# A change to a kernel

A Trainium2 kernel in Tile for eight cores. Each change is traced through the code before it is run; then its result is given, and at the end why.

## The inputs

From the reference program:

~~~python
kernel_name = 'mk_decoder_postln_d1_seqx_r4_31ab53'
~~~

The reference program's inputs, by name, type and shape, before any split over the cores:

~~~text
x: bfloat16 [4, 512, 512]
ctx_2048: bfloat16 [4, 512, 512]
L0_attn_ln_g: bfloat16 [512]
L0_attn_ln_b: bfloat16 [512]
L0_attn_Wq: bfloat16 [512, 512]
L0_attn_bq: bfloat16 [512]
L0_attn_Wk: bfloat16 [512, 512]
L0_attn_bk: bfloat16 [512]
L0_attn_Wv: bfloat16 [512, 512]
L0_attn_bv: bfloat16 [512]
L0_attn_Wo: bfloat16 [512, 512]
L0_attn_bo: bfloat16 [512]
L0_ffn_router_weight: bfloat16 [512, 64]
L0_ffn_gate_proj: bfloat16 [64, 512, 192]
L0_ffn_up_proj: bfloat16 [64, 512, 192]
L0_ffn_down_proj: bfloat16 [64, 192, 512]
~~~

## The kernel

This version passes the check below. Parts that the changes do not touch are left out, as marked.

~~~python
import numpy as np
import concourse.bass as bass
import concourse.tile as tile
from concourse import mybir
BF = mybir.dt.bfloat16
F16 = mybir.dt.float16
F32 = mybir.dt.float32
I32 = mybir.dt.int32
U32 = mybir.dt.uint32
ALU = mybir.AluOpType
AF = mybir.ActivationFunctionType
AX = mybir.AxisListType.X
GROUPS = [list(range(8))]
NEG = -1.0e9
SCALE = 1.0 / float(np.sqrt(32.0))
def input_shard_spec():
    b = ("core_a", "core_b")
    e = ("core_a", "core_b", "hbm")
    return {
        "x": (b, None, None),
        "ctx_2048": (b, None, None),
        "L0_ffn_gate_proj": (e, None, None),
        "L0_ffn_up_proj": (e, None, None),
        "L0_ffn_down_proj": (e, None, None),
    }
def _consts():
# ... lines 27 to 32 left out
    iotas = np.tile(np.repeat(np.arange(16.0), 8), 16)[None, :].repeat(128, 0)
# ... lines 34 to 44 left out
    trash = np.tile(2049.0 + p[:, None] + 128.0 * np.arange(2)[None, :], (1, 8))
    return cb.astype(np.float32), ch.astype(np.float32), trash.astype(np.float32)
def kernel(tc, ins, outs):
    nc = tc.nc
# ... lines 49 to 54 left out
    for c in range(8):
        aux[c, 1, :, 0:128] = NEG if c % 2 == 0 else 0.0
        aux[c, 2, :, 128:256] = 0.0 if c % 2 == 0 else NEG
    import ml_dtypes
    cb_d = nc.inline_tensor(cb_np, name="cst_b")
# ... lines 60 to 63 left out
    with contextlib.ExitStack() as es:
        W = es.enter_context(tc.sbuf_pool(name="w", bufs=1))
        wk = es.enter_context(tc.sbuf_pool(name="wk", bufs=2))
        es_at = contextlib.ExitStack()
        AT = es_at.enter_context(tc.sbuf_pool(name="at", bufs=1))
        ps = es.enter_context(tc.psum_pool(name="ps", bufs=1))
        def pa(name, shape=(128, 512), dt=F32):
            return ps.tile(list(shape), dt, tag="a", bufs=3, name=name)
        def pb(name):
            return ps.tile([128, 1024], F32, tag="b", bufs=2, name=name)
        om = ps.tile([128, 512], F32, tag="o", bufs=1, name="om")
        EV = mybir.EngineType
        es_m = contextlib.ExitStack()
# ... lines 77 to 79 left out
        wu = W.tile([128, 512], BF, name="wu")
        nc.vector.memset(wu[:], 0.0)
        half = W.tile([128, 4], F32, name="half")
# ... lines 83 to 87 left out
        xk = AT.tile([128, 4, 512], BF, name="xk")
        for i in range(4):
            xd = nc.sync.dma_start(out=xk[:, i, :], in_=ins["x"][0, bass.ds(blk[i], 128), :])
        id32 = W.tile([128, 128], F32, name="id32")
        nc.scalar.dma_start(out=id32[:], in_=cb_d[:, 0:128])
        gb = W.tile([128, 2, 4], BF, name="gb")
        nc.scalar.dma_start(out=gb[:, 0, :], in_=ins["L0_attn_ln_g"][:].rearrange("(p k) -> p k", k=4))
        nc.scalar.dma_start(out=gb[:, 1, :], in_=ins["L0_attn_ln_b"][:].rearrange("(p k) -> p k", k=4))
        def wload(name, eng, pat="(p k) n -> p k n"):
            t = AT.tile([128, 4, 512], BF, tag=name, name=name)
            kw = {"k": 4} if "(p k)" in pat else {"m": 4}
            eng.dma_start(out=t[:], in_=ins[name][:, :].rearrange(pat, **kw))
            return t
        st1 = AT.tile([128, 16, 768], BF, name="st1")
        st2 = AT.tile([128, 16, 768], BF, name="st2")
# ... lines 103 to 105 left out
        cb = W.tile([128, 512], BF, name="cb")
# ... lines 107 to 111 left out
        brow = AT.tile([12, 128], BF, name="brow")
        for i, n in enumerate(("bq", "bk", "bv")):
            nc.sync.dma_start(out=brow[4 * i:4 * i + 4, :], in_=ins["L0_attn_" + n][:].rearrange("(m p) -> m p", m=4))
        ctx = AT.tile([128, 4, 512], BF, name="ctx")
# ... lines 116 to 118 left out
        gbf = W.tile([128, 2, 4], F32, name="gbf")
        vh = AT.tile([128, 4, 16, 33], BF, name="vh")
        vl = AT.tile([128, 4, 16, 33], BF, name="vl")
        v2 = AT.tile([128, 4, 16, 33], BF, name="v2")
        pg = nc.dram_tensor("pg", [2304, 512], BF)
        xg = nc.dram_tensor("xg", [2048, 512], BF)
        def warm(n):
            for _ in range(n):
                nc.tensor.matmul(om[:, 392:512], wu[:, 0:128], wu[:, 0:120], start=True, stop=True)
        def ln_rs(mv):
            rs = wk.tile([128, 1], F32, tag="rs", bufs=8, name="rs")
            nc.gpsimd.tensor_scalar_add(rs[:], mv[:, 1:2], 1e-5)
            nc.gpsimd.tensor_tensor(rs[:], rs[:], half[:, 0:1], ALU.pow)
            return rs
        def ln_stats(y):
            st = wk.tile([128, 6], F32, tag="st", bufs=4, name="st")
            nc.vector.bn_stats(st[:], y)
            mv = wk.tile([128, 2], F32, tag="mv", bufs=8, name="mv")
            nc.vector.bn_aggr(mv[:], st[:])
            return mv, ln_rs(mv)
        def ln_apply(dst, y, mv, rs):
            nc.vector.tensor_scalar(dst, y, mv[:, 0:1], rs[:, 0:1], ALU.subtract, ALU.mult)
        warm(70)
        xn = AT.tile([128, 4, 512], F32, tag="A", name="xn")
        mv4 = wk.tile([128, 4, 2], F32, bufs=1, name="mv4")
        rs4 = wk.tile([128, 4], F32, bufs=1, name="rs4")
        nb4 = wk.tile([128, 4], F32, bufs=1, name="nb4")
        def stats4(i):
            st = wk.tile([128, 6], F32, tag="st", bufs=4, name="st")
            nc.vector.bn_stats(st[:], xk[:, i, :])
            nc.vector.bn_aggr(mv4[:, i, :], st[:])
        def rs_nb(i, n):
            r = rs4[:, i:i + n]
            nc.gpsimd.tensor_scalar_add(r, mv4[:, i:i + n, 1], 1e-5)
            nc.gpsimd.tensor_tensor(r, r, half[:, 0:n], ALU.pow)
        def nb_xn(i, n):
            nc.vector.scalar_tensor_tensor(nb4[:, i:i + n], mv4[:, i:i + n, 0], -1.0, rs4[:, i:i + n], ALU.mult, ALU.mult)
            for j in range(i, i + n):
                nc.scalar.activation(out=xn[:, j, :], in_=xk[:, j, :], func=AF.Identity, scale=rs4[:, j:j + 1], bias=nb4[:, j:j + 1])
# ... lines 158 to 168 left out
        xh = AT.tile([128, 4, 512], BF, tag="B", name="xh")
        xl = AT.tile([128, 4, 512], BF, tag="C", name="xl")
        for k in range(4):
# ... lines 172 to 176 left out
            if k:
                warm(2)
            nc.scalar.activation(out=xh[:, k, :], in_=tp[:], func=AF.Identity, scale=gbf[:, 0, k:k + 1])
            nc.vector.scalar_tensor_tensor(xl[:, k, :], tp[:], gbf[:, 0, k:k + 1], xh[:, k, :], ALU.mult, ALU.subtract)
        bps = pa("bps", [128, 12], BF)
        nc.tensor.transpose(bps[:], brow[:], ident[0:12, 0:12])
        bcol = W.tile([128, 12], F32, name="bcol")
        nc.vector.tensor_copy(bcol[:], bps[:])
        cbp = om[:, 0:12]
        def bias(i, w_):
            for m in range(4):
                for k in range(4):
                    nc.tensor.matmul(cbp[:, 4 * i + m:4 * i + m + 1], w_[:, k, 128 * m:128 * (m + 1)], gb[:, 1, k:k + 1], start=(k == 0), stop=(k == 3))
        bias(0, wq)
        bias(1, wkk)
        nc.vector.tensor_tensor(bcol[:, 0:8], bcol[:, 0:8], cbp[:, 0:8], ALU.add)
        wo = wload("L0_attn_Wo", nc.scalar, "(m p) n -> p m n")
        borow = AT.tile([1, 512], BF, name="borow")
        nc.scalar.dma_start(out=borow[:], in_=ins["L0_attn_bo"][:].rearrange("(o n) -> o n", o=1))
        wr = W.tile([128, 4, 64], BF, name="wr")
# ... lines 197 to 203 left out
        dn = [AT.tile([128, 4, 768], BF, tag=f"D{i}", name=f"dn{i}") for i in range(3)]
        def own(t, k):
            return t[:, k, :].rearrange("p (a o t) -> p a o t", a=2, o=2)[:, :, 0, :]
        st1v = st1[:].rearrange("p (m r) t -> p m r t", r=4)
        for mp in range(2):
            ms = slice(2 * mp, 2 * mp + 2)
            for m in (2 * mp, 2 * mp + 1):
                kp = pb("kp")
                cols = slice(128 * m, 128 * (m + 1))
                for k in range(4):
                    nc.tensor.matmul(kp[:, 0:512], wkk[:, k, cols], xh[:, k, :], start=(k == 0), stop=False)
                    nc.tensor.matmul(kp[:, 0:512], wkk[:, k, cols], xl[:, k, :], start=False, stop=(k == 3))
                for k in range(4):
                    qo = kp[:, 512:768].rearrange("p (a t) -> p a t", a=2)
                    nc.tensor.matmul(qo, wq[:, k, cols], own(xh, k), start=(k == 0), stop=False)
                    nc.tensor.matmul(qo, wq[:, k, cols], own(xl, k), start=False, stop=(k == 3))
                nc.scalar.activation(out=dn[0][:, m, 256:768], in_=kp[:, 0:512], func=AF.Identity, bias=bcol[:, 4 + m:5 + m])
                nc.vector.scalar_tensor_tensor(dn[1][:, m, 256:768], kp[:, 0:512], bcol[:, 4 + m:5 + m], dn[0][:, m, 256:768], ALU.add, ALU.subtract)
                nc.gpsimd.tensor_copy(dn[2][:, m, 256:768], dn[0][:, m, 256:768])
                nc.scalar.activation(out=dn[0][:, m, 0:256], in_=kp[:, 512:768], func=AF.Identity, bias=bcol[:, m:m + 1])
                nc.vector.scalar_tensor_tensor(dn[2][:, m, 0:256], kp[:, 512:768], bcol[:, m:m + 1], dn[0][:, m, 0:256], ALU.add, ALU.subtract)
                nc.gpsimd.tensor_copy(dn[1][:, m, 0:256], dn[0][:, m, 0:256])
            for b3 in range(3):
                for r in range(4):
                    eng = (nc.scalar if mp == 0 else nc.sync, nc.gpsimd, nc.sync)[b3]
                    eng.dma_start(out=st1v[32 * b3:32 * b3 + 32, ms, r, :], in_=dn[b3][32 * r:32 * r + 32, ms, :])
        cT = AT.tile([128, 4, 512], BF, tag="A", name="cT")
        st2v = st2[:].rearrange("p (m r) t -> p m r t", r=4)
        def ctxt(m):
            tp = pa("tpc", [128, 512], BF)
            for i in range(4):
                nc.tensor.transpose(tp[:, 128 * i:128 * (i + 1)], ctx[:, i, 128 * m:128 * (m + 1)], ident)
            nc.scalar.copy(cT[:, m, :], tp[:])
            if m == 3:
                for r in range(4):
                    for row in (0, 32):
                        nc.gpsimd.dma_start(out=st2v[row:row + 32, :, r, 256:768], in_=cT[32 * r:32 * r + 32, :, :])
        vps = {}
        def vproj(i, half_):
            if half_ == 0:
                vps[i] = pa("vp")
            vp = vps[i]
            for k in (0, 1) if half_ == 0 else (2, 3):
                nc.tensor.matmul(vp[:], xh[:, k, 128 * i:128 * (i + 1)], wv[:, k, :], start=(k == 0), stop=False)
                nc.tensor.matmul(vp[:], xl[:, k, 128 * i:128 * (i + 1)], wv[:, k, :], start=False, stop=(k == 3))
            if half_ == 1:
                vp3 = vp[:].rearrange("p (h d) -> p h d", h=16)
                nc.scalar.copy(vh[:, i, :, 0:32], vp3)
                nc.vector.tensor_tensor(vl[:, i, :, 0:32], vp3, vh[:, i, :, 0:32], ALU.subtract)
        def vbias():
            bias(2, wv)
            nc.vector.tensor_tensor(bcol[:, 8:12], bcol[:, 8:12], cbp[:, 8:12], ALU.add)
            for m in range(4):
                nc.vector.tensor_copy(bvr[:, 0, m, :], bcol[:, 8 + m:9 + m].to_broadcast([128, 128]))
                nc.vector.tensor_scalar(bvr[:, 1, m, :], bvr[:, 0, m, :], -1.0, bcol[:, 8 + m:9 + m], ALU.mult, ALU.add)
        nc.gpsimd.memset(v2[:, :, :, 32:33], 1.0)
        for i in range(4):
            nc.gpsimd.tensor_copy(v2[:, i, :, 0:32], ctx[:, i, :].rearrange("p (h d) -> p h d", h=16))
        gw = W.tile([128, 8, 4, 192], BF, name="gw")
        uw = W.tile([128, 8, 4, 192], BF, name="uw")
        d0 = W.tile([128, 8, 512], BF, name="d0")
        d1 = W.tile([128, 8, 512], BF, name="d1")
        gu1 = W.tile([128, 8, 4, 128], BF, name="gu1")
        ch = W.tile([128, 2336], F16, name="ch")
        trash = W.tile([128, 16], F32, name="trash")
        nc.gpsimd.dma_start(out=ch[:], in_=ch_d[:, :])
        nc.gpsimd.dma_start(out=trash[:], in_=tr_d[:, :])
        bvr = AT.tile([128, 2, 4, 128], BF, name="bvr")
        def g_load(q):
            e2 = slice(2 * q, 2 * q + 2)
            nc.sync.dma_start(out=gw[:, e2], in_=ins["L0_ffn_gate_proj"][e2, :, :].rearrange("e (p k) n -> p e k n", k=4))
            nc.gpsimd.tensor_copy(gu1[:, e2, :, 0:64], gw[:, e2, :, 128:192])
        def u_load(q):
            e2 = slice(2 * q, 2 * q + 2)
            nc.sync.dma_start(out=uw[:, e2], in_=ins["L0_ffn_up_proj"][e2, :, :].rearrange("e (p k) n -> p e k n", k=4))
            nc.gpsimd.tensor_copy(gu1[:, e2, :, 64:128], uw[:, e2, :, 128:192])
        def d_load(q):
            e4 = slice(4 * q, 4 * q + 4)
            nc.sync.dma_start(out=d0[:, e4], in_=ins["L0_ffn_down_proj"][e4, 0:128, :].rearrange("e p n -> p e n"))
            nc.sync.dma_start(out=d1[0:64, e4], in_=ins["L0_ffn_down_proj"][e4, 128:192, :].rearrange("e p n -> p e n"))
        def z_load(a, n):
            nc.sync.dma_start(out=pg[128 * a:128 * (a + n), :].rearrange("(a p) d -> p a d", p=128), in_=wu[:].unsqueeze(1).to_broadcast([128, n, 512]))
# ... lines 286 to 295 left out
        class Attention:
            def __init__(self, sx, r0, vs, post):
                self.sx, self.r0, self.vs, self.post = sx, r0, vs, post
                self.nm, self.P = {}, {}
            def q(self, hd, a):
                return self.sx[:, hd, 128 * a:128 * a + 128]
            def k(self, hd, lo, hi):
                return self.sx[:, hd, 256 + lo:256 + hi]
            def p1(self, a, u):
                g, c = u // 4, u % 4
                if c == 0:
                    self.nm[a, g] = wk.tile([128, 8 if a == 0 else 4], BF, tag=f"nm{a}", bufs=3, name="nm")
                xa = pa("s1")
                if a == 0:
                    for j in range(2):
                        hd = 2 * u + j
                        nc.tensor.matmul(xa[:, 256 * j:256 * j + 256], self.q(hd, 0), self.k(hd, 0, 256), start=True, stop=True)
                        nc.tensor.matmul(xa[:, 256 * j:256 * j + 128], ident, tri, start=False, stop=True, skip_group_check=True)
                    nc.vector.reduce_max(self.nm[a, g][:, 2 * c:2 * c + 2], xa[:].rearrange("p (j k) -> p j k", j=2), axis=AX, negate=True)
                else:
                    nc.tensor.matmul(xa[:], self.q(u, 1), self.k(u, 0, 512), start=True, stop=True)
                    nc.tensor.matmul(xa[:, 256:384], ident, tri, start=False, stop=True, skip_group_check=True)
                    nc.vector.reduce_max(self.nm[a, g][:, c:c + 1], xa[:], axis=AX, negate=True)
            def row(self, a, g):
                n = 8 if a == 0 else 4
                mt = om[0:n, 264:392]
                nc.tensor.matmul(mt, self.nm[a, g][:], ident, start=True, stop=True)
                mts = wk.tile([8, 128], BF, tag="mts", bufs=3, name="mts")
                nc.vector.tensor_copy(mts[0:n, :], mt)
                rd = nc.sync.dma_start(out=self.sx[self.r0:self.r0 + 1, n * g:n * g + n, 128 * a:128 * a + 128], in_=mts[0:n, :])
                with tc.issue_after(rd.ins):
                    paced.pop(0)()
            def s2(self, a, u):
                tt = pb("s2")
                nk = 2 if a == 0 else 4
                for j in range(8 // nk):
                    hd = 8 // nk * u + j
                    for kb in range(nk):
                        c0 = 128 * (nk * j + kb)
                        nc.tensor.matmul(tt[:, c0:c0 + 128], self.k(hd, 128 * kb, 128 * kb + 128), self.q(hd, a), start=True, stop=True)
                        if kb == 2 * a:
                            nc.tensor.matmul(tt[:, c0:c0 + 128], tri, ident, start=False, stop=True, skip_group_check=True)
                t = AT.tile([128, 1024], F16, tag="pT", bufs=5, name="pT")
                nc.scalar.activation(out=t[:], in_=tt[:], func=AF.Exp, scale=SCALE)
                self.P[a, u] = t
            def av(self, a, g):
                n, nk = (8, 2) if a == 0 else (4, 4)
                o0 = 0 if a == 0 else 132 * (g % 2)
                o = om[:, o0:o0 + 33 * n].rearrange("p (i d) -> p i d", i=n)
                for i in range(n):
                    src = self.P[a, 2 * g + 2 * i // n]
                    i2 = i % (n // 2)
                    c, tot = 0, nk * len(self.vs)
                    for kb in range(nk):
                        c0 = 128 * (nk * i2 + kb)
                        for v_ in self.vs:
                            nc.tensor.matmul(o[:, i, :], src[:, c0:c0 + 128], v_[:, kb, n * g + i, :], start=(c == 0), stop=(c == tot - 1))
                            c += 1
                rc = wk.tile([128, 8, 1], F32, tag="rc", bufs=2, name="rc")
                nc.vector.reciprocal(rc[:, 0:n], o[:, :, 32:33])
                aof = wk.tile([128, 256], F32, tag="aof", bufs=2, name="aof")
                nc.vector.tensor_tensor(aof[:, 0:32 * n].rearrange("p (i d) -> p i d", i=n), o[:, :, 0:32], rc[:, 0:n].to_broadcast([128, n, 32]), ALU.mult)
                self.post(a, g, aof[:, 0:32 * n])
        aoT = AT.tile([128, 4, 2, 2, 128], BF, tag="B", name="aoT")
        hls = {}
        def post1(a, g, aof):
            w_ = 256 if a == 0 else 128
            hl = wk.tile([128, 2, 256], BF, tag="hl", bufs=4, name="hl")
            nc.scalar.copy(hl[:, 0, 0:w_], aof)
            nc.vector.tensor_tensor(hl[:, 1, 0:w_], aof, hl[:, 0, 0:w_], ALU.subtract)
            for m in range(w_ // 128):
                hls[a, w_ // 128 * g + m] = hl[:, :, 128 * m:128 * m + 128]
        xr = AT.tile([128, 2, 512], F32, tag="L0_attn_Wk", name="xr")
        xrp = AT.tile([128, 2, 2, 512], BF, tag="L0_attn_Wq", name="xrp")
        def resid():
            cps = pa("cps")
            for m in range(4):
                for f in range(2):
                    nc.tensor.matmul(cps[:], bvr[:, f, m, :], wo[:, m, :], start=(m == 0 and f == 0), stop=False)
            nc.tensor.matmul(cps[:], cb[0:1, 384:512], borow[:], start=False, stop=True)
            for a in range(2):
                nc.vector.tensor_tensor(xr[:, a, :], cps[:], xk[:, 2 * a, :], ALU.add)
                nc.gpsimd.tensor_copy(xrp[:, a, 0, :], xr[:, a, :])
                nc.gpsimd.tensor_tensor(xrp[:, a, 1, :], xr[:, a, :], xrp[:, a, 0, :], ALU.subtract)
        yps = {}
        def aot(a, ms):
            tp = pa("tpo", [128, 4, 2, 128], BF)
            for i, m in enumerate(ms):
                for f in range(2):
                    nc.tensor.transpose(tp[:, i, f, :], hls[a, m][:, f, :], ident)
            nc.scalar.copy(aoT[:, ms[0]:ms[-1] + 1, a], tp[:, 0:len(ms)])
        def wom(a, ms):
            if 0 in ms:
                yps[a] = pa("yp")
                for f in range(2):
                    nc.tensor.matmul(yps[a][:], ident, xrp[:, a, f, :], start=(f == 0), stop=False)
            for m in ms:
                for f in range(2):
                    nc.tensor.matmul(yps[a][:], aoT[:, m, a, f, :], wo[:, m, :], start=False, stop=(m == 3 and f == 1))
        x1 = AT.tile([128, 2, 512], F32, tag="A", name="x1")
        x1hls = AT.tile([128, 2, 16, 64], BF, tag="D0", name="x1hls")
        def ln1(a):
            yp = yps[a]
            mv, rs = ln_stats(yp[:])
            nb = wk.tile([128, 1], F32, tag="nb", bufs=4, name="nb")
            nc.vector.scalar_tensor_tensor(nb[:], mv[:, 0:1], -1.0, rs[:], ALU.mult, ALU.mult)
            v = lambda t: t.rearrange("p (h d) -> p h d", h=16)
            nc.scalar.activation(out=x1hls[:, a, :, 0:32], in_=v(yp[:]), func=AF.Identity, scale=rs[:, 0:1], bias=nb[:, 0:1])
            ln_apply(x1[:, a, :], yp[:], mv, rs)
            nc.vector.tensor_tensor(x1hls[:, a, :, 32:64], v(x1[:, a, :]), x1hls[:, a, :, 0:32], ALU.subtract)
        def x1t(a):
            for g in range(2):
                tq = pa("tpq", [64, 8, 128], BF)
                for i in range(8):
                    nc.tensor.transpose(tq[:, i, :], x1hls[:, a, 8 * g + i, :], ident)
                (nc.scalar.copy if g == 0 else nc.vector.tensor_copy)(st2[0:64, 8 * g:8 * g + 8, 128 * a:128 * a + 128], tq[:])
        y2 = AT.tile([128, 2, 512], F32, tag="L0_attn_Wv", name="y2")
        ysts = wk.tile([128, 2, 4, 6], F32, bufs=1, name="ysts")
        def post2(a, g, aof):
            w_ = 256 if a == 0 else 128
            cols = slice(w_ * g, w_ * g + w_)
            (nc.vector if a == 1 and g == 3 else nc.gpsimd).tensor_tensor(y2[:, a, cols], aof, x1[:, a, cols], ALU.add)
            nc.vector.bn_stats(ysts[:, a, g, :], y2[:, a, cols])
        x2f = W.tile([128, 2, 512], F32, name="x2f")
        x2 = W.tile([128, 2, 512], BF, name="x2")
        x2T = AT.tile([128, 4, 256], F32, tag="C", name="x2T")
        wr32 = W.tile([128, 4, 64], F32, name="wr32")
        nc.gpsimd.tensor_copy(wr32[:], wr[:])
        wt = W.tile([128, 8, 2, 8], BF, name="wt")
        m8 = W.tile([128, 2, 8], F32, name="m8")
        nm = W.tile([128, 2], F32, name="nmr")
        sm = W.tile([128, 2], F32, name="sm")
        ex = W.tile([128, 2, 64], F32, name="ex")
        em = W.tile([128, 2, 64], F32, name="em")
        def ln2(a):
            mv = wk.tile([128, 2], F32, tag="mv", bufs=8, name="mv")
            nc.vector.bn_aggr(mv[:], ysts[:, a, 0:2 + 2 * a, :].rearrange("p m s -> p (m s)"))
            rs = ln_rs(mv)
            ln_apply(x2f[:, a, :], y2[:, a, :], mv, rs)
        def x2t(a):
            tq = pa("tpr", [128, 4, 128])
            for k in range(4):
                nc.tensor.transpose(tq[:, k, :], x2f[:, a, k::4], id32[:])
            nc.scalar.copy(x2T[:, :, 128 * a:128 * (a + 1)], tq[:])
            nc.gpsimd.tensor_copy(x2[:, a, :], x2f[:, a, :])
        def router(a):
            lp = pa("lp", [128, 64])
            for k in range(4):
                nc.tensor.matmul(lp[:], x2T[:, k, 128 * a:128 * (a + 1)], wr32[:, k, :], start=(k == 0), stop=(k == 3))
            nc.vector.max(m8[:, a, :], lp[:])
            nc.vector.tensor_scalar_mul(nm[:, a:a + 1], m8[:, a, 0:1], -1.0)
            nc.scalar.activation(out=ex[:, a, :], in_=lp[:], func=AF.Exp, bias=nm[:, a:a + 1])
            nc.vector.tensor_scalar_max(ex[:, a, :], ex[:, a, :], 1e-30)
            nc.vector.scalar_tensor_tensor(em[:, a, :], lp[:], m8[:, a, 7:8], ex[:, a, :], ALU.is_ge, ALU.mult, accum_out=sm[:, a:a + 1])
            nc.vector.reciprocal(sm[:, a:a + 1], sm[:, a:a + 1])
            nc.vector.tensor_scalar_mul(wt[:, :, a, :], em[:, a, :].rearrange("p (s e) -> p s e", s=8), sm[:, a:a + 1])
        s_, c_ = Attention(st1, 96, (vh, vl), post1), Attention(st2, 64, (v2,), post2)
        plan = [
            ("V00 V01 Q0 Q1 V10 Q2 Q3 V11 P0 P1 R00 P2 P3 V20 Q4 Q5 R10 S00 Q6 V21 S01 Q7 C0 P4 P5 A00 R01 P6 S10 P7 V30 P8 S11 V31 P9 R11 S02", s_),
            ("P10 C1 P11 A10 S03 VB P12 R12 S12 P13 A01 P14 C2 S13 P15 RS T00 A11 C3 R13 S14 T01 S15 W0 N0 A12 S16 S17", s_),
            ("X0", s_), ("Q0 Q1", c_), ("A13 T10 W10", s_), ("Q2 Q3", c_), ("T11 W11 N1", s_), ("Q4 Q5 R00 Q6 Q7 S00 R01 S01", c_),
            ("X1", s_), ("P0 P1 S02 P2 S03 P3 A00 P4 R10 P5 A01 P6 P7 S10 P8 R11 P9 L0 S11 P10 P11 S12 M0 A10 P12 R12 P13 S13 O0 P14 A11 P15 S14 R13 S15 A12 S16 S17 A13 L1", c_),
        ]
        for ops, at in plan:
            for op in ops.split():
                k_, v_ = op[0], op[1:]
                if op == "VB":
                    vbias()
                elif op == "RS":
                    resid()
                elif k_ == "P":
                    at.p1(1, int(v_))
                elif k_ == "Q":
                    at.p1(0, int(v_))
                elif k_ == "R":
                    at.row(int(v_[0]), int(v_[1]))
                elif k_ == "S":
                    at.s2(int(v_[0]), int(v_[1]))
                elif k_ == "A":
                    at.av(int(v_[0]), int(v_[1]))
                elif k_ == "C":
                    ctxt(int(v_))
                elif k_ == "V":
                    vproj(int(v_[0]), int(v_[1]))
                elif k_ == "T":
                    aot(int(v_[0]), {"00": [0, 1], "01": [2, 3], "10": [0, 1, 2], "11": [3]}[v_])
                elif k_ == "W":
                    wom(int(v_[0]), {"0": [0, 1, 2, 3], "10": [0, 1, 2], "11": [3]}[v_])
                elif k_ == "N":
                    ln1(int(v_))
                elif k_ == "X":
                    x1t(int(v_))
                elif k_ == "L":
                    ln2(int(v_))
                elif k_ == "M":
                    x2t(int(v_))
                elif k_ == "O":
                    router(int(v_))
        warm(10)
        x2t(1)
        warm(4)
        router(1)
        warm(28)
        sj = wk.tile([128, 1], F32, name="sj")
        nc.scalar.activation(out=sj[:], in_=sm[:, 1:2], func=AF.Silu)
        wall = W.tile([128, 8, 2, 8], BF, name="wall")
        with tc.collective(replica_groups=GROUPS, shared_outs=[wall[:], xg[:, :]], sems=3) as cc:
# ... lines 503 to 505 left out
            for a in range(2):
                incs.append(cc.remote_dma_broadcast_einops(xg[1024 * a:1024 * (a + 1), :], x2[:, a, :], remote_sem=cc.sems[1 + a],
                                                           repeat="R p d -> S (R p) d"))
            cc.wait_inc(cc.sems[0], i1, acquire=[wall[:]])
# ... lines 510 to 512 left out
        MO = es.enter_context(tc.sbuf_pool(name="mo", bufs=1, reuse_waits="tile"))
        x2l = MO.tile([128, 2, 512], BF, name="x2l")
        for a in range(2):
            nc.gpsimd.tensor_tensor(x2l[:, a, :], x2f[:, a, :], x2[:, a, :], ALU.subtract)
        wl = W.tile([128, 16, 8], F16, name="wl")
        mk = W.tile([128, 16, 8], BF, name="mk")
        wv4 = wall[:].rearrange("p (b h) a e -> p b h a e", h=2)
        for bk, (hh, a) in enumerate(((0, 0), (1, 0), (1, 1), (0, 1))):
            nc.vector.tensor_single_scalar(mk[:].rearrange("p (b k) e -> p b k e", k=4)[:, :, bk, :], wv4[:, :, hh, a, :], 0.0, ALU.is_gt)
        pp = pa("pos")
        nc.tensor.matmul(pp[:, 0:128], ustr, mk[:].rearrange("p c e -> p (c e)"), start=True, stop=False)
        for c in range(15):
            nc.tensor.matmul(pp[:, 8 * (c + 1):128].rearrange("p (c e) -> p c e", e=8), ones,
                             mk[:, c:c + 1, :].to_broadcast([128, 15 - c, 8]), start=False, stop=(c == 14))
        for bk, (hh, a) in enumerate(((0, 0), (1, 0), (1, 1), (0, 1))):
            nc.vector.tensor_copy(wl[:].rearrange("p (b k) e -> p b k e", k=4)[:, :, bk, :], wv4[:, :, hh, a, :])
        off = W.tile([128, 128], F32, name="off")
        nc.vector.tensor_scalar(off[:], mk[:].rearrange("p c e -> p (c e)"), -4096.0, 4096.0, ALU.mult, ALU.add)
        pi = W.tile([128, 128], I32, name="pi")
        nc.vector.tensor_tensor(pi[:], pp[:, 0:128], off[:], ALU.add)
        hi_i = W.tile([128, 2, 128], I32, name="hi_i")
        nc.vector.tensor_single_scalar(hi_i[:, 0, :], pi[:], 4, ALU.arith_shift_right)
        nc.vector.tensor_single_scalar(hi_i[:, 1, :], pi[:], 15, ALU.bitwise_and)
        hl16 = W.tile([128, 2, 128], F16, name="hl16")
        nc.vector.tensor_copy(hl16[:], hi_i[:])
        H = MO.tile([128, 16, 128], F16, name="H")
        L = MO.tile([128, 16, 128], F16, name="L")
        RW = MO.tile([128, 2, 16, 128], F16, name="RW")
# ... lines 541 to 548 left out
        for f in range(2):
            D = pa("D", [128, 128])
# ... lines 551 to 553 left out
        E2 = MO.tile([128, 2, 8, 2, 16], F16, name="E2")
        E3 = MO.tile([128, 2, 16, 16], F32, name="E3")
        S = W.tile([128, 2, 16], F32, name="S")
        gidx = W.tile([128, 16], U32, name="gidx")
        tz = W.tile([128, 16], F32, name="tz")
        sidx = W.tile([128, 16], U32, name="sidx")
        S2 = pa("S2")
        for f in range(2):
            nc.vector.tensor_tensor(E2[:, f], Ds[f][:].rearrange("p (s e o) -> p e o s", e=8, o=1).to_broadcast([128, 8, 2, 16]),
                                    emask.unsqueeze(3).to_broadcast([128, 8, 2, 16]), ALU.mult)
            nc.tensor.matmul(S2[:, 256 * f:256 * f + 256], rmat, E2[:, f].rearrange("p e b s -> p (e b s)"), start=True, stop=True)
            nc.vector.tensor_tensor(E3[:, f], S2[:, 256 * f:256 * f + 256].rearrange("p (x s) -> p x s", s=16), lomask.unsqueeze(1).to_broadcast([128, 16, 16]), ALU.mult)
            nc.vector.reduce_sum(S[:, f, :], E3[:, f], axis=AX)
            if f == 0:
                nc.vector.tensor_scalar(gidx[:], S[:, 0, :], -1.0, 0.0, ALU.add, ALU.max)
                warm(24)
        nc.vector.scalar_tensor_tensor(tz[:], S[:, 0, :], 0.0, trash[:], ALU.is_equal, ALU.mult)
        nc.vector.scalar_tensor_tensor(sidx[:], S[:, 0, :], -1.0, tz[:], ALU.add, ALU.add)
        es_x = contextlib.ExitStack()
        es_x.enter_context(tc.manual_schedule(engines={EV.Pool}))
        xs, xeTs, gps, hs_, scat = {}, {}, {}, {}, {}
        hbuf = [MO.tile([128, 512], BF, name=f"hbuf{i}") for i in range(3)]
        for i in range(3):
            nc.vector.memset(hbuf[i][64:128, 256:512], 0.0)
        def gather(e):
            for b in range(2):
                xs[e, b] = MO.tile([128, 512], BF, tag="xs", bufs=16, name="xs")
                nc.gpsimd.indirect_dma_start(out=xs[e, b][:], out_offset=None, in_=xg[:, :],
                                             in_offset=bass.IndirectOffsetOnAxis(ap=gidx[:, 2 * e + b:2 * e + b + 1], axis=0))
        def xpose(e):
            tp = pa("tpe", [128, 4, 256], BF)
            for b in range(2):
                for k in range(4):
                    nc.tensor.transpose(tp[:, k, 128 * b:128 * (b + 1)], xs[e, b][:, k::4], ident)
            xeTs[e] = MO.tile([128, 4, 256], BF, tag="xeT", bufs=3, name="xeT")
            nc.vector.tensor_copy(xeTs[e][:], tp[:])
        def gateup(e):
            gp = pb("gp")
            for w_, off_ in ((gw[:, e, :, 0:128], 0), (uw[:, e, :, 0:128], 256), (gu1[:, e], 512)):
                for k in range(4):
                    nc.tensor.matmul(gp[:, off_:off_ + 256], w_[:, k, :], xeTs[e][:, k, :], start=(k == 0), stop=(k == 3))
            s0 = MO.tile([128, 512], BF, tag="s0", bufs=2, name="s0")
            hh = hbuf[e % 3]
            nc.scalar.activation(out=s0[:, 0:256], in_=gp[:, 0:256], func=AF.Silu)
            nc.vector.tensor_tensor(hh[:, 0:256], s0[:, 0:256], gp[:, 256:512], ALU.mult)
            nc.scalar.activation(out=s0[0:64, 256:512], in_=gp[0:64, 512:768], func=AF.Silu)
            nc.vector.tensor_tensor(hh[0:64, 256:512], s0[0:64, 256:512], gp[64:128, 512:768], ALU.mult)
            hs_[e] = hh
        def down(e):
            for b in range(2):
                yp = pa("yp2")
                nc.tensor.matmul(yp[:], hs_[e][:, 128 * b:128 * b + 128], d0[:, e, :], start=True, stop=False)
                nc.tensor.matmul(yp[:], hs_[e][:, 256 + 128 * b:256 + 128 * b + 128], d1[:, e, :], start=False, stop=True)
                ys = MO.tile([128, 512], BF, tag="ys", bufs=12, name="ys")
                nc.scalar.activation(out=ys[:], in_=yp[:], func=AF.Copy, scale=S[:, 1, 2 * e + b:2 * e + b + 1])
                scat[e, b] = ys
        def scatter(e):
            first = None
            for b in range(2):
                c = 2 * e + b
                di = nc.gpsimd.indirect_dma_start(out=pg[:, :], out_offset=bass.IndirectOffsetOnAxis(ap=sidx[:, c:c + 1], axis=0),
                                                  in_=scat[e, b][:], in_offset=None, compute_op=ALU.add)
                if b == 1:
                    tc.declare_no_dep(di.ins, first.ins, reason="the two halves of an expert hold different tokens")
                first = di
# ... lines 619 to 632 left out
        part = MO.tile([128, 2, 8, 512], BF, name="part")
# ... lines 634 to 647 left out
        xo = MO.tile([128, 2, 512], BF, name="xo")
# ... lines 649 to 656 left out
        fin = MO.tile([128, 2, 8, 512], BF, name="fin")
# ... lines 658 to 670 left out
~~~

## The check

Each version is built for the chip and then run in the instruction-level simulator with its race detector on. The run must end, and the outputs must be finite and agree with the reference within bounds. A version can fail by a data race, a semaphore race, a deadlock, NaN or inf, wrong values, a read of memory that it has not written, or a refusal by the build. The simulator fills memory that was never written with NaN and refuses most reads of bytes that still belong to an earlier tile. Tile gives a tile its slot at its first write; tiles of one tag take their slots in the order in which the code first writes them, while other ready work may be reordered; a deadlock over slots is found when the kernel is built.

## Change 1, to the kernel above

~~~diff
--- before.py
+++ after.py
@@ -69,8 +69,10 @@
         ps = es.enter_context(tc.psum_pool(name="ps", bufs=1))
         def pa(name, shape=(128, 512), dt=F32):
             return ps.tile(list(shape), dt, tag="a", bufs=3, name=name)
-        def pb(name):
-            return ps.tile([128, 1024], F32, tag="b", bufs=2, name=name)
+        def pb(name, shape=(128, 512), dt=F32):
+            return ps.tile(list(shape), dt, tag="b", bufs=3, name=name)
+        def py(name):
+            return ps.tile([128, 512], F32, tag="y", bufs=1, name=name)
         om = ps.tile([128, 512], F32, tag="o", bufs=1, name="om")
         EV = mybir.EngineType
         es_m = contextlib.ExitStack()
@@ -208,20 +210,20 @@
         for mp in range(2):
             ms = slice(2 * mp, 2 * mp + 2)
             for m in (2 * mp, 2 * mp + 1):
-                kp = pb("kp")
+                kp, qp = pa("kp"), pb("qp")
                 cols = slice(128 * m, 128 * (m + 1))
                 for k in range(4):
-                    nc.tensor.matmul(kp[:, 0:512], wkk[:, k, cols], xh[:, k, :], start=(k == 0), stop=False)
-                    nc.tensor.matmul(kp[:, 0:512], wkk[:, k, cols], xl[:, k, :], start=False, stop=(k == 3))
+                    nc.tensor.matmul(kp[:], wkk[:, k, cols], xh[:, k, :], start=(k == 0), stop=False)
+                    nc.tensor.matmul(kp[:], wkk[:, k, cols], xl[:, k, :], start=False, stop=(k == 3))
                 for k in range(4):
-                    qo = kp[:, 512:768].rearrange("p (a t) -> p a t", a=2)
+                    qo = qp[:, 0:256].rearrange("p (a t) -> p a t", a=2)
                     nc.tensor.matmul(qo, wq[:, k, cols], own(xh, k), start=(k == 0), stop=False)
                     nc.tensor.matmul(qo, wq[:, k, cols], own(xl, k), start=False, stop=(k == 3))
-                nc.scalar.activation(out=dn[0][:, m, 256:768], in_=kp[:, 0:512], func=AF.Identity, bias=bcol[:, 4 + m:5 + m])
-                nc.vector.scalar_tensor_tensor(dn[1][:, m, 256:768], kp[:, 0:512], bcol[:, 4 + m:5 + m], dn[0][:, m, 256:768], ALU.add, ALU.subtract)
+                nc.scalar.activation(out=dn[0][:, m, 256:768], in_=kp[:], func=AF.Identity, bias=bcol[:, 4 + m:5 + m])
+                nc.vector.scalar_tensor_tensor(dn[1][:, m, 256:768], kp[:], bcol[:, 4 + m:5 + m], dn[0][:, m, 256:768], ALU.add, ALU.subtract)
                 nc.gpsimd.tensor_copy(dn[2][:, m, 256:768], dn[0][:, m, 256:768])
-                nc.scalar.activation(out=dn[0][:, m, 0:256], in_=kp[:, 512:768], func=AF.Identity, bias=bcol[:, m:m + 1])
-                nc.vector.scalar_tensor_tensor(dn[2][:, m, 0:256], kp[:, 512:768], bcol[:, m:m + 1], dn[0][:, m, 0:256], ALU.add, ALU.subtract)
+                nc.scalar.activation(out=dn[0][:, m, 0:256], in_=qp[:, 0:256], func=AF.Identity, bias=bcol[:, m:m + 1])
+                nc.vector.scalar_tensor_tensor(dn[2][:, m, 0:256], qp[:, 0:256], bcol[:, m:m + 1], dn[0][:, m, 0:256], ALU.add, ALU.subtract)
                 nc.gpsimd.tensor_copy(dn[1][:, m, 0:256], dn[0][:, m, 0:256])
             for b3 in range(3):
                 for r in range(4):
@@ -230,7 +232,7 @@
         cT = AT.tile([128, 4, 512], BF, tag="A", name="cT")
         st2v = st2[:].rearrange("p (m r) t -> p m r t", r=4)
         def ctxt(m):
-            tp = pa("tpc", [128, 512], BF)
+            tp = pb("tpc", [128, 512], BF)
             for i in range(4):
                 nc.tensor.transpose(tp[:, 128 * i:128 * (i + 1)], ctx[:, i, 128 * m:128 * (m + 1)], ident)
             nc.scalar.copy(cT[:, m, :], tp[:])
@@ -241,7 +243,7 @@
         vps = {}
         def vproj(i, half_):
             if half_ == 0:
-                vps[i] = pa("vp")
+                vps[i] = pb("vp")
             vp = vps[i]
             for k in (0, 1) if half_ == 0 else (2, 3):
                 nc.tensor.matmul(vp[:], xh[:, k, 128 * i:128 * (i + 1)], wv[:, k, :], start=(k == 0), stop=False)
@@ -303,7 +305,7 @@
                 return self.sx[:, hd, 256 + lo:256 + hi]
             def p1(self, a, u):
                 g, c = u // 4, u % 4
-                if c == 0:
+                if (a, g) not in self.nm:
                     self.nm[a, g] = wk.tile([128, 8 if a == 0 else 4], BF, tag=f"nm{a}", bufs=3, name="nm")
                 xa = pa("s1")
                 if a == 0:
@@ -328,14 +330,14 @@
             def s2(self, a, u):
                 tt = pb("s2")
                 nk = 2 if a == 0 else 4
-                for j in range(8 // nk):
-                    hd = 8 // nk * u + j
+                for j in range(4 // nk):
+                    hd = 4 // nk * u + j
                     for kb in range(nk):
                         c0 = 128 * (nk * j + kb)
                         nc.tensor.matmul(tt[:, c0:c0 + 128], self.k(hd, 128 * kb, 128 * kb + 128), self.q(hd, a), start=True, stop=True)
                         if kb == 2 * a:
                             nc.tensor.matmul(tt[:, c0:c0 + 128], tri, ident, start=False, stop=True, skip_group_check=True)
-                t = AT.tile([128, 1024], F16, tag="pT", bufs=5, name="pT")
+                t = AT.tile([128, 512], F16, tag="pT", bufs=10, name="pT")
                 nc.scalar.activation(out=t[:], in_=tt[:], func=AF.Exp, scale=SCALE)
                 self.P[a, u] = t
             def av(self, a, g):
@@ -343,8 +345,8 @@
                 o0 = 0 if a == 0 else 132 * (g % 2)
                 o = om[:, o0:o0 + 33 * n].rearrange("p (i d) -> p i d", i=n)
                 for i in range(n):
-                    src = self.P[a, 2 * g + 2 * i // n]
-                    i2 = i % (n // 2)
+                    src = self.P[a, 4 * g + 4 * i // n]
+                    i2 = i % (n // 4)
                     c, tot = 0, nk * len(self.vs)
                     for kb in range(nk):
                         c0 = 128 * (nk * i2 + kb)
@@ -368,7 +370,7 @@
         xr = AT.tile([128, 2, 512], F32, tag="L0_attn_Wk", name="xr")
         xrp = AT.tile([128, 2, 2, 512], BF, tag="L0_attn_Wq", name="xrp")
         def resid():
-            cps = pa("cps")
+            cps = py("cps")
             for m in range(4):
                 for f in range(2):
                     nc.tensor.matmul(cps[:], bvr[:, f, m, :], wo[:, m, :], start=(m == 0 and f == 0), stop=False)
@@ -379,14 +381,14 @@
                 nc.gpsimd.tensor_tensor(xrp[:, a, 1, :], xr[:, a, :], xrp[:, a, 0, :], ALU.subtract)
         yps = {}
         def aot(a, ms):
-            tp = pa("tpo", [128, 4, 2, 128], BF)
+            tp = pb("tpo", [128, 4, 2, 128], BF)
             for i, m in enumerate(ms):
                 for f in range(2):
                     nc.tensor.transpose(tp[:, i, f, :], hls[a, m][:, f, :], ident)
             nc.scalar.copy(aoT[:, ms[0]:ms[-1] + 1, a], tp[:, 0:len(ms)])
         def wom(a, ms):
             if 0 in ms:
-                yps[a] = pa("yp")
+                yps[a] = py("yp")
                 for f in range(2):
                     nc.tensor.matmul(yps[a][:], ident, xrp[:, a, f, :], start=(f == 0), stop=False)
             for m in ms:
@@ -405,7 +407,7 @@
             nc.vector.tensor_tensor(x1hls[:, a, :, 32:64], v(x1[:, a, :]), x1hls[:, a, :, 0:32], ALU.subtract)
         def x1t(a):
             for g in range(2):
-                tq = pa("tpq", [64, 8, 128], BF)
+                tq = pb("tpq", [64, 8, 128], BF)
                 for i in range(8):
                     nc.tensor.transpose(tq[:, i, :], x1hls[:, a, 8 * g + i, :], ident)
                 (nc.scalar.copy if g == 0 else nc.vector.tensor_copy)(st2[0:64, 8 * g:8 * g + 8, 128 * a:128 * a + 128], tq[:])
@@ -433,13 +435,13 @@
             rs = ln_rs(mv)
             ln_apply(x2f[:, a, :], y2[:, a, :], mv, rs)
         def x2t(a):
-            tq = pa("tpr", [128, 4, 128])
+            tq = pb("tpr", [128, 4, 128])
             for k in range(4):
                 nc.tensor.transpose(tq[:, k, :], x2f[:, a, k::4], id32[:])
             nc.scalar.copy(x2T[:, :, 128 * a:128 * (a + 1)], tq[:])
             nc.gpsimd.tensor_copy(x2[:, a, :], x2f[:, a, :])
         def router(a):
-            lp = pa("lp", [128, 64])
+            lp = pb("lp", [128, 64])
             for k in range(4):
                 nc.tensor.matmul(lp[:], x2T[:, k, 128 * a:128 * (a + 1)], wr32[:, k, :], start=(k == 0), stop=(k == 3))
             nc.vector.max(m8[:, a, :], lp[:])
@@ -450,47 +452,38 @@
             nc.vector.reciprocal(sm[:, a:a + 1], sm[:, a:a + 1])
             nc.vector.tensor_scalar_mul(wt[:, :, a, :], em[:, a, :].rearrange("p (s e) -> p s e", s=8), sm[:, a:a + 1])
         s_, c_ = Attention(st1, 96, (vh, vl), post1), Attention(st2, 64, (v2,), post2)
-        plan = [
-            ("V00 V01 Q0 Q1 V10 Q2 Q3 V11 P0 P1 R00 P2 P3 V20 Q4 Q5 R10 S00 Q6 V21 S01 Q7 C0 P4 P5 A00 R01 P6 S10 P7 V30 P8 S11 V31 P9 R11 S02", s_),
-            ("P10 C1 P11 A10 S03 VB P12 R12 S12 P13 A01 P14 C2 S13 P15 RS T00 A11 C3 R13 S14 T01 S15 W0 N0 A12 S16 S17", s_),
-            ("X0", s_), ("Q0 Q1", c_), ("A13 T10 W10", s_), ("Q2 Q3", c_), ("T11 W11 N1", s_), ("Q4 Q5 R00 Q6 Q7 S00 R01 S01", c_),
-            ("X1", s_), ("P0 P1 S02 P2 S03 P3 A00 P4 R10 P5 A01 P6 P7 S10 P8 R11 P9 L0 S11 P10 P11 S12 M0 A10 P12 R12 P13 S13 O0 P14 A11 P15 S14 R13 S15 A12 S16 S17 A13 L1", c_),
-        ]
-        for ops, at in plan:
-            for op in ops.split():
-                k_, v_ = op[0], op[1:]
-                if op == "VB":
-                    vbias()
-                elif op == "RS":
-                    resid()
-                elif k_ == "P":
-                    at.p1(1, int(v_))
-                elif k_ == "Q":
-                    at.p1(0, int(v_))
-                elif k_ == "R":
-                    at.row(int(v_[0]), int(v_[1]))
-                elif k_ == "S":
-                    at.s2(int(v_[0]), int(v_[1]))
-                elif k_ == "A":
-                    at.av(int(v_[0]), int(v_[1]))
-                elif k_ == "C":
-                    ctxt(int(v_))
-                elif k_ == "V":
-                    vproj(int(v_[0]), int(v_[1]))
-                elif k_ == "T":
-                    aot(int(v_[0]), {"00": [0, 1], "01": [2, 3], "10": [0, 1, 2], "11": [3]}[v_])
-                elif k_ == "W":
-                    wom(int(v_[0]), {"0": [0, 1, 2, 3], "10": [0, 1, 2], "11": [3]}[v_])
-                elif k_ == "N":
-                    ln1(int(v_))
-                elif k_ == "X":
-                    x1t(int(v_))
-                elif k_ == "L":
-                    ln2(int(v_))
-                elif k_ == "M":
-                    x2t(int(v_))
-                elif k_ == "O":
-                    router(int(v_))
+        plan = """
+            s.V10 s.VB s.V11 s.V00 s.Q2 s.RS s.Q0 s.Q1 s.Q3 s.V01 s.Q5 s.V20 s.Q6 s.Q7 s.R00 s.Q4 s.P0 s.V21 s.P7 s.R01 s.P3 s.V30
+            s.P6 s.S00 s.V31 s.S04 s.P2 s.P1 s.P5 s.S01 s.S02 s.P11 s.R10 s.S07 s.P4 s.S06 s.P8 s.P9 s.S05 s.R11 s.P10 s.S03 s.A01
+            s.S11 s.S10 s.R12 s.P14 s.S13 s.P13 s.S14 s.S17 s.A00 s.S16 s.S12 s.S15 s.P12 s.T01 s.P15 s.A10 s.S110 s.R13 s.T00
+            s.S111 s.S18 s.A11 s.W0 s.S112 s.N0 s.S19 s.S113 s.S115 s.A12 s.S114 s.C3 s.C2 w14 s.A13 s.T10 s.X0 s.W10 s.T11 s.C1
+            c.Q2 s.W11 c.Q5 s.N1 c.Q6 c.Q7 s.C0 w5 c.Q4 c.Q3 w5 c.Q1 c.R01 c.Q0 w16 s.X1 w6 c.S06 c.R00 c.S04 c.S05 c.P7 c.P9 c.P1
+            c.S07 c.P8 c.P0 c.A01 c.S02 c.S01 c.P3 c.S00 c.P6 c.S03 c.P2 c.P4 c.P5 c.R10 c.P11 c.P10 w8 c.R11 c.P12 c.P13 w8 c.S12
+            c.R12 c.S10 c.S13 c.S11 c.P15 c.S16 c.P14 c.S17 c.S14 c.A00 c.R13 c.S19 c.S15 c.S110 c.A10 c.S111 c.S18 c.L0 w4 c.A11
+            c.S113 c.S115 c.S114 c.A12 c.S112 c.M0 c.A13 c.O0 c.L1 w47 w9
+        """
+        for op in plan.split():
+            if op[0] == "w":
+                warm(int(op[1:]))
+                continue
+            at = s_ if op[0] == "s" else c_
+            k_, v_ = op[2], op[3:]
+            if v_ == "B":
+                vbias()
+            elif v_ == "S":
+                resid()
+            elif k_ == "P":
+                at.p1(1, int(v_))
+            elif k_ == "Q":
+                at.p1(0, int(v_))
+            elif k_ in "RSAV":
+                {"R": at.row, "S": at.s2, "A": at.av, "V": vproj}[k_](int(v_[0]), int(v_[1:]))
+            elif k_ == "T":
+                aot(int(v_[0]), {"00": [0, 1], "01": [2, 3], "10": [0, 1, 2], "11": [3]}[v_])
+            elif k_ == "W":
+                wom(int(v_[0]), {"0": [0, 1, 2, 3], "10": [0, 1, 2], "11": [3]}[v_])
+            else:
+                {"C": ctxt, "N": ln1, "X": x1t, "L": ln2, "M": x2t, "O": router}[k_](int(v_))
         warm(10)
         x2t(1)
         warm(4)
@@ -588,16 +581,16 @@
             xeTs[e] = MO.tile([128, 4, 256], BF, tag="xeT", bufs=3, name="xeT")
             nc.vector.tensor_copy(xeTs[e][:], tp[:])
         def gateup(e):
-            gp = pb("gp")
-            for w_, off_ in ((gw[:, e, :, 0:128], 0), (uw[:, e, :, 0:128], 256), (gu1[:, e], 512)):
+            gp, gq = pb("gp"), pb("gq", [128, 256])
+            for w_, dst in ((gw[:, e, :, 0:128], gp[:, 0:256]), (uw[:, e, :, 0:128], gp[:, 256:512]), (gu1[:, e], gq[:])):
                 for k in range(4):
-                    nc.tensor.matmul(gp[:, off_:off_ + 256], w_[:, k, :], xeTs[e][:, k, :], start=(k == 0), stop=(k == 3))
+                    nc.tensor.matmul(dst, w_[:, k, :], xeTs[e][:, k, :], start=(k == 0), stop=(k == 3))
             s0 = MO.tile([128, 512], BF, tag="s0", bufs=2, name="s0")
             hh = hbuf[e % 3]
             nc.scalar.activation(out=s0[:, 0:256], in_=gp[:, 0:256], func=AF.Silu)
             nc.vector.tensor_tensor(hh[:, 0:256], s0[:, 0:256], gp[:, 256:512], ALU.mult)
-            nc.scalar.activation(out=s0[0:64, 256:512], in_=gp[0:64, 512:768], func=AF.Silu)
-            nc.vector.tensor_tensor(hh[0:64, 256:512], s0[0:64, 256:512], gp[64:128, 512:768], ALU.mult)
+            nc.scalar.activation(out=s0[0:64, 256:512], in_=gq[0:64, :], func=AF.Silu)
+            nc.vector.tensor_tensor(hh[0:64, 256:512], s0[0:64, 256:512], gq[64:128, :], ALU.mult)
             hs_[e] = hh
         def down(e):
             for b in range(2):
~~~

### Trace

1. The hunks, in order.
 - PSUM helpers: `pb` goes from two two-bank tiles to three one-bank tiles; a new `py` has tag "y", one bank.
 - K/Q projection: `kp` moves to tag a, and a new `qp` takes tag b.
 - `ctxt` and `vproj` move to tag b.
 - `p1`: the nm tile is made on the first use of (a, g).
 - `s2`/`av`: half-size units, pT `[128, 512]` with 10 slots, new unit indices.
 - `resid` and `wom` move to tag y; `aot`, `x1t`, `x2t` and `router` move to tag b.
 - The plan is replaced by a new order with prefixed tokens; `warm` calls enter it.
 - `gateup` splits into `gp` and `gq`.

2. PSUM space. Before: a 3 + b 2×2 + o 1 = 8 banks. After: a 3 + b 3 + y 1 + o 1 = 8. The Trainium skill's PSUM page gives 8 banks of 2 KiB per partition. `tpo` is 4·2·128 bf16 = 2048 bytes, `tpq` is 8·128 bf16 = 2048, and `tpr` is 512 fp32 = 2048. Each fits one bank, so space closes.

3. K/Q projection. `kp[:]` is 512 fp32 and `qp[:, 0:256]` is viewed as two runs of 128. Each accumulation group has its own bank, so neither `start` clears the other's bits. The readers take the same ranges as the writers. Nothing is lost here.

4. Score units. For a=0, nk=2, so j runs over 2 and hd = 2u+j, with u from 0 to 7. For a=1, nk=4, j is 0, hd = u, with u from 0 to 15. In `av` with n=8, `4 * g + 4 * i // n` is 4g + i//2 and i2 = i%2. At g=1, i=5 this is unit 6, half 1, heads 12 and 13, so head 13 = 8+5. With n=4 the unit is 4g+i and i2=0. The largest c0 is 384 and the slice ends at 512. The indices agree, and "S110" parses as a=1, u=10.

5. Do the rows and P units keep their order? In s, R00 follows Q2 Q0 Q1 Q3; R01 follows Q5 Q6 Q7 Q4; R10 follows P0 P3 P2 P1; R11 follows P7 P6 P5 P4; R12 follows P11 P8 P9 P10; R13 follows P14 P13 P12 P15. In c, R01 follows Q5 Q6 Q7 Q4, and S06 and later units follow their rows. Each `self.nm` entry exists by then, at most three per tag are live, and twelve `paced.pop(0)()` calls remain. This is sound.

6. Do ten pT slots hold? In s: eight a=0 units, A01 frees four, S11 S10 S13 S14 S17 make nine, A00 frees four. In c: after A01, the units S02 S01 S00 S03 plus S12 S10 S13 S11 S16 S17 make ten, and S14 is an eleventh before A00. Its Exp must wait for A00. A00's matmuls read only P[0, 0..3], already made, and PE reaches them without that Exp, because S14's own scores sit in one of three b banks. So this stalls at worst and is not a cycle.

7. Tag y. cps is read in `resid`, then W0 makes yps[0], N0 reads it, then W10 makes yps[1] and N1 reads it. Each follows the readers of the one before. VB precedes RS, so `bvr` and the bias columns exist. This closes.

8. hl has four slots. A01, A00, T01 frees one, A10, T00 frees one, A11, A12 and A13 bring four live, then T10 and T11. It closes. aoT (tag "B", shared with xh) is first written at T01, after V31.

9. Tag "A" of pool AT has `bufs=1` and three users: `xn`, then `cT = AT.tile([128, 4, 512], BF, tag="A", name="cT")`, then `x1 = AT.tile([128, 2, 512], F32, tag="A", name="x1")`. Does the new plan keep all C steps before N0? The old plan had C0 C1 C2 C3 and only then N0. The new one reads "s.W0 s.S112 s.N0 s.S19 ... s.A12 s.S114 s.C3 s.C2 w14 ... s.C1 ... s.N1 c.Q6 c.Q7 s.C0". N0 comes first, so x1 is written first (by `ln_apply(x1[:, a, :], ...)`) and takes the single slot after xn. `nc.scalar.copy(cT[:, m, :], tp[:])` of C3 is then the first write of cT, and it needs that slot.

10. When does x1 give the slot back? Its accessors include N1 (`ln_apply` for a=1) and every `post2`, which computes `y2 = aof + x1[:, a, cols]`, the last at c.A13. The release waits for all of them. Does any `post2` need cT? c.A01 reads P of c.S04 to c.S07, whose scores use `self.k` = `st2[:, hd, 256:...]`. Rows 0 to 31 and 32 to 63 of that range are filled only by the DMAs in `ctxt` at m == 3, which read cT. So cT's copy waits for the release of x1, which waits for `post2`, which waits for the c scores, which wait for the DMA out of cT, which waits for cT's copy. That is a cycle among data and slot dependences. No free engine can break it, because the tag has no second slot.

11. A second fault in the same place: the DMAs are issued inside `if m == 3:` and read `cT[32 * r:32 * r + 32, :, :]`, all four m. With C3 run first, columns m = 0, 1, 2 are unwritten when the code issues those reads, and the later C2, C1 and C0 are never sent to st2. That would give NaN or an unwritten read, if the run got so far. Also, c.Q2 and c.Q5 stand in the plan before C0, so they would use K from that early transfer.

12. `gateup`. gp holds gate at 0:256 and up at 256:512, one bank; their groups run one after the other, and a finished group loses no data to the next `start`. gq is `[128, 256]`, and `gq[64:128, :]` is the old up tail. The two tiles per expert use three b slots, and both are read in the same call. This part is sound. `_consts` is partly left out and does not touch the finding.

13. Weighing. The pT pressure of step 6 resolves. The slot cycle of steps 9 and 10 holds on every schedule, because x1 and cT share one slot, are first written in reversed order, and x1's last readers depend on cT. It is met when the kernel is built, before any simulated DMA could read the unwritten part of cT. The forecast is a deadlock, with the unwritten read of step 11 as second.

Verdict before the run: it deadlocks (chance of passing: 3 in 100).

### Result

The version deadlocked.

~~~text
concourse.bass_interp.DeadlockException: Deadlock detected!
Tile cT_473 (needed by I-1183, InstTensorCopy from kernel.py::238) is waiting for a slot of tag 'A' of pool 'at' (bufs=1); all of that tag's slots are held by x1_494.
If the tiles on a line above must be live at the same time, raise bufs= for their tag or give some of them another tag.
Core 0, ins I-1184, InstDMACopy from kernel.py::242 deadlocked waiting for instruction I-1183, InstTensorCopy from kernel.py::238 to complete in instruction I-1184
Core 0, ins I-1185, InstDMACopy from kernel.py::242 deadlocked waiting for instruction I-1183, InstTensorCopy from kernel.py::238 to complete in instruction I-1185
Core 0, ins I-1197, InstTensorCopy from kernel.py::238 deadlocked waiting for instruction I-1188, InstDMACopy from kernel.py::242 to complete in instruction I-1197
Core 0, ins I-1197, InstTensorCopy from kernel.py::238 deadlocked waiting 
~~~

## Trying a fix

Steps 9 and 10: cT_473 (I-1183, line 238) waits for the slot of tag A held by x1_494; DMAs I-1184 and I-1185 wait behind it. Ascending C steps before s.N0 cure this and step 11's early transfer; reordering only C0 to C3 would leave the cycle.

~~~diff
--- before.py
+++ after.py
@@ -457,6 +457,6 @@
             s.P6 s.S00 s.V31 s.S04 s.P2 s.P1 s.P5 s.S01 s.S02 s.P11 s.R10 s.S07 s.P4 s.S06 s.P8 s.P9 s.S05 s.R11 s.P10 s.S03 s.A01
             s.S11 s.S10 s.R12 s.P14 s.S13 s.P13 s.S14 s.S17 s.A00 s.S16 s.S12 s.S15 s.P12 s.T01 s.P15 s.A10 s.S110 s.R13 s.T00
-            s.S111 s.S18 s.A11 s.W0 s.S112 s.N0 s.S19 s.S113 s.S115 s.A12 s.S114 s.C3 s.C2 w14 s.A13 s.T10 s.X0 s.W10 s.T11 s.C1
-            c.Q2 s.W11 c.Q5 s.N1 c.Q6 c.Q7 s.C0 w5 c.Q4 c.Q3 w5 c.Q1 c.R01 c.Q0 w16 s.X1 w6 c.S06 c.R00 c.S04 c.S05 c.P7 c.P9 c.P1
+            s.S111 s.S18 s.A11 s.C0 s.C1 s.C2 s.C3 s.W0 s.S112 s.N0 s.S19 s.S113 s.S115 s.A12 s.S114 w14 s.A13 s.T10 s.X0 s.W10 s.T11
+            c.Q2 s.W11 c.Q5 s.N1 c.Q6 c.Q7 w5 c.Q4 c.Q3 w5 c.Q1 c.R01 c.Q0 w16 s.X1 w6 c.S06 c.R00 c.S04 c.S05 c.P7 c.P9 c.P1
             c.S07 c.P8 c.P0 c.A01 c.S02 c.S01 c.P3 c.S00 c.P6 c.S03 c.P2 c.P4 c.P5 c.R10 c.P11 c.P10 w8 c.R11 c.P12 c.P13 w8 c.S12
             c.R12 c.S10 c.S13 c.S11 c.P15 c.S16 c.P14 c.S17 c.S14 c.A00 c.R13 c.S19 c.S15 c.S110 c.A10 c.S111 c.S18 c.L0 w4 c.A11
~~~

Tag A is then written in the order xn, cT, x1, and cT's last readers, the DMAs of C3, depend on nothing from x1. All four column blocks exist when C3 sends them, ahead of c.Q2. Each tpc holds one of three b slots only until its copy, and space stays at eight banks, since no tag, `bufs` or shape changes. The remaining risk is a use of `pb` in left-out lines, or the eleventh pT unit of step 6, which should only stall. A pass is likely. Chance of passing: 84 in 100.

The patched version passed the check.

The run confirms that ascending C steps before `s.N0` let the build finish and the outputs agree, and that step 6's eleventh pT unit makes no deadlock; the patched version was not run on a chip. This cures the fault. It gives up the plan's spread of the C steps, which now stand in one run before `s.W0`. `if m == 3:` still relies on C3 being last; a count of finished copies would mend that.

## Why change 1 failed

The deciding rule comes from the rules of the check: a tile takes its slot at its first write, tiles of one tag are first written in code order, and tag "A" of pool AT has one slot. The old plan protected these lines by running C0, C1, C2, C3 in that order, all before N0, so that cT was written and sent before x1 asked for the slot. In the new plan x1 holds the slot first. It gives it up only after the last `post2`, and every `post2` needs c scores whose K rows are sent out of cT, so cT never gets the slot.

On a chip. The build stops while the instructions are being ordered, so no program exists and nothing reaches a chip.

The trace in hindsight. The forecast was right. Steps 9 and 10 decided it and hold; the message confirms the slot and its holder. Step 11's second fault, the DMAs issued with C3 run first, never showed as a wrong value, because the build stopped earlier. The patched version lacks it: C3 is the last C step and stands before the first c step. Step 6's eleventh pT tile before c.A00 is still in the patched version, whose pass fits the reading that it does not deadlock.

To carry over. When a plan is reordered, list the tiles that share a tag and check that their first writes keep an order in which no tile that waits for a slot is needed for the last uses of the tiles that hold all of the tag's slots. With one slot, as here, a single earlier holder is enough to block. Check too any step that acts on a fixed index, such as `if m == 3:`, as though it ran last.
